# A change to a kernel

A Trainium2 kernel in raw Bass. Each change is traced through the code before it is run; then its result is given, and at the end why.

## The inputs

From the reference program:

~~~python
kernel_name = 'mk_xattn_ffn_d1_seqx_r4_268c5f'
~~~

The reference program's inputs, by name, type and shape:

~~~text
x: float32 [2, 1024, 256]
ctx_1024: float32 [2, 77, 256]
mask_BxSxS2_bk1: bool [2, 1024, 77]
L0_xattn_Wq: float32 [256, 1024]
L0_xattn_Wk: float32 [256, 1024]
L0_xattn_Wv: float32 [256, 1024]
L0_xattn_Wo: float32 [1024, 256]
L0_xattn_bo: float32 [256]
L0_ffn_w1: float32 [8, 704, 256]
L0_ffn_w2: float32 [8, 256, 704]
L0_ffn_w3: float32 [8, 704, 256]
L0_ffn_new_w1: float32 [1, 704, 256]
L0_ffn_new_w2: float32 [1, 256, 704]
L0_ffn_new_w3: float32 [1, 704, 256]
L0_ffn_gate_weight: float32 [8, 256]
L0_ffn_new_gate_weight: float32 [1, 256]
L0_ffn_gate_bias: float32 [1]
~~~

## The kernel

This version passes the check below. Parts that the changes do not touch are left out, as marked.

~~~python
from contextlib import ExitStack
import itertools
import numpy as np
import concourse.bass as bass
from concourse import mybir
F32, F16, BF16 = mybir.dt.float32, mybir.dt.float16, mybir.dt.bfloat16
I32, U32, U8 = mybir.dt.int32, mybir.dt.uint32, mybir.dt.uint8
ALU = mybir.AluOpType
ACT = mybir.ActivationFunctionType
AX = mybir.AxisListType
P = 128
B, N, D = 2, 1024, 256
T = B * N
J = 77
# ... lines 15 to 19 left out
PAIRS = HEADS // 2
PJ = 2 * J
KD = D // P
E9 = 9
HID = 704
HC = 6
HB = 2 * HID // P
HCUT = HID // P * P
NT = T // P
TPB = NT // B
NF = (2 * T - E9) // P + E9
TR = T + 2 * P
W13C = KD * 2 * HID
WC = W13C + HC * D
# ... lines 34 to 37 left out
NF2 = NF - NF1
FAR = 65536.0
QC = WC // 4
# ... lines 41 to 45 left out
C_ID, C_TRI, C_IOTA, C_LT, C_TOK, C_P = 0, 128, 256, 384, 465, 481
C_ALL = 483
def at_least(eng, sem, n):
    if n > 0:
        eng.wait_ge(sem, n)
def build(nc, x, ctxT, mask, wq, wk, wv, wo, bo, wt, gate, gbias, consts, out):
    with ExitStack() as ctx:
        def sb(name, shape, dt):
            return ctx.enter_context(nc.sbuf_tensor(name, shape, dt))
        def sem(name):
            return ctx.enter_context(nc.semaphore(name))
        def sems(name, n):
            return [sem(f"{name}{k}") for k in range(n)]
        acc = out
        xn2_rows = nc.dram_tensor("xn2_rows", [TR, D], F32, kind="Internal").ap()
        w_all = sb("w_all", [P, E9 * 2 * WC], F16)
        con = sb("con", [P, C_ALL], F32)
# ... lines 63 to 66 left out
        bo_b = sb("bo_b", [P, D], F32)
# ... lines 68 to 76 left out
        idx_all = sb("idx_all", [P, NF], U32)
        cw_all = sb("cw_all", [P, NF], F32)
        eid = sb("eid", [P, NF], I32)
# ... lines 80 to 82 left out
        ps = ctx.enter_context(nc.psum_tensor("ps", [P, 8, 512], F32))
# ... lines 84 to 90 left out
        LATE = EARLY * 2 * WC
# ... lines 92 to 102 left out
        assert o >= 2 * WC * 2, o
# ... lines 104 to 107 left out
        b_hi, o = lview(o, [B, NCH, D], F16)
        assert o <= (E9 - EARLY) * 2 * WC * 2, o
        o = 2 * WC * 2
# ... lines 111 to 119 left out
        b_lo, o = view(work, o, [B, NCH, D], F16)
        xrb, o = view(work, o, [2, D], F32)
        x1b, o = view(work, o, [2, D], F32)
        xn2b, o = view(work, o, [2, D], F32)
        xn2t, o = view(work, o, [KD, P], F32)
        ROUTE = o
        xbuf, o = view(work, o, [2, D], F32)
        xnb, o = view(work, o, [2, D], F32)
# ... lines 128 to 143 left out
        xg, o = view(work, o, [2, D], F32)
        xs, o = view(work, o, [2, 2 * D], F16)
        xt, o = view(work, o, [2, 2 * KD, P], F16)
        sg, o = view(work, o, [2, HID], F32)
        hs, o = view(work, o, [2, HB * P], F16)
        ht, o = view(work, o, [2, HB, P], F16)
        yb, o = view(work, o, [2, D], F32)
# ... lines 151 to 163 left out
        pro = w_all[:, 2 * WC:LATE]
# ... lines 165 to 172 left out
        wq_sb, o = pview(o, [INNER // P, D], F32)
        wk_sb, o = pview(o, [KD, INNER], F32)
        wv_sb, o = pview(o, [KD, INNER], F32)
        wo_sb, o = pview(o, [INNER // P, D], F32)
# ... lines 177 to 179 left out
        assert o <= 5 * 2 * WC * 2, o
        top_val = con[:, C_TRI:C_TRI + 2 * NT + 6]
        top_idx = con[:, C_TRI + 2 * NT + 6:C_TRI + 4 * NT + 12].bitcast(U32)
        held = con[:, C_TRI + 4 * NT + 12:C_TRI + 4 * NT + 12 + NF].bitcast(I32)
        assert 4 * NT + 12 + NF <= P
        x_all = w_all[:, 0:NT * D * 2].bitcast(F32).rearrange("p (i d) -> p i d", d=D)
        R = {}
# ... lines 187 to 199 left out
                R["ecmp"], _ = view(work, o, [NF2, E9], F32)
            if name == "u1":
                R["ueq2"], o2 = view(work, o, [2, NT, NF2], F16)
            R[name], o = view(work, o, shape, dt)
            o = (o + 3) // 4 * 4
        assert max(o, o2) <= ROUTE_END, (o, o2, ROUTE_END)
        con_in, bc_in, ctx_in, mask_in = (sem(n) for n in ("con_in", "bc_in", "ctx_in", "mask_in"))
        wk_in, wq_in, wv_in = sems("wk_in", 2), sems("wq_in", 4), sems("wv_in", 2)
        wo_in, xall_in, half_mm = sems("wo_in", 2), sems("xall_in", 3), sem("half_mm")
        setup = sem("setup")
        cpy = sem("cpy")
        mask_ok = sem("mask_ok")
        stats1, stat1_ok, rstd1 = sem("stats1"), sem("stat1_ok"), sem("rstd1")
        vz_ok, kv_mm, k_ok = (sem(n) for n in ("vz_ok", "kv_mm", "k_ok"))
        v_half = sems("v_half", 2)
        a_mm, a_hi_ok, a_lo_ok = sem("a_mm"), sem("a_hi_ok"), sem("a_lo_ok")
        b_mm, b_hi_ok, b_lo_ok = sem("b_mm"), sem("b_hi_ok"), sem("b_lo_ok")
        w_in = sems("w_in", SLOTS)
        w_sc_ok, w_hi_ok, w_lo_ok = sem("w_sc_ok"), sem("w_hi_ok"), sem("w_lo_ok")
        x_in, xr_in = sems("x_in", 2), sems("xr_in", 2)
        x1_out, xn2_out, xn2_late = sems("x1_out", 2), sems("xn2_out", 2), sems("xn2_late", 2)
        xn_ok, xt_mm, xh_ok, xl_ok, sc_mm = (sem(n) for n in ("xn_ok", "xt_mm", "xh_ok", "xl_ok", "sc_mm"))
        max_ok, sub_ok, exp_ok, sum_ok, rec_ok, norm_ok = (sem(n) for n in (
            "max_ok", "sub_ok", "exp_ok", "sum_ok", "rec_ok", "norm_ok"))
        pt_mm, ph_ok, pl_ok, out_mm, xb_ok, x1_ok = (sem(n) for n in ("pt_mm", "ph_ok", "pl_ok", "out_mm", "xb_ok", "x1_ok"))
        st_ok, mv_ok, ve_ok, rstd_ok, xn2_ok = (sem(n) for n in ("st_ok", "mv_ok", "ve_ok", "rstd_ok", "xn2_ok"))
        xn2t_mm, xn2t_ok, gate_mm, lg_ok = (sem(n) for n in ("xn2t_mm", "xn2t_ok", "gate_mm", "lg_ok"))
        rt = sem("rt")
        cut_ok, max8_ok = sem("cut_ok"), sem("max8_ok")
        x0_mm, x0h_ok, x0l_ok = sem("x0_mm"), sem("x0h_ok"), sem("x0l_ok")
        s16_ok, rank_mm, top_ok, sig_ok, v1_ok, u1_ok, v2_ok, map_mm, idx_ok, eid_ok, tab_ok, held_ok = (sem(n) for n in (
            "s16_ok", "rank_mm", "top_ok", "sig_ok", "v1_ok", "u1_ok", "v2_ok", "map_mm", "idx_ok", "eid_ok", "tab_ok", "held_ok"))
        zero_ok, zero_out, clear = sem("zero_ok"), sem("zero_out"), sem("clear")
        g_in, s_out = sems("g_in", 2), sems("s_out", 2)
        fxh_ok, fxl_ok, w13_mm, silu_ok, h_ok = (sem(n) for n in (
# ... lines 235 to 240 stand in the diff
        W_PRE = 4
        WARM, WARM_IDS, WARM_OUT = 40, 30, 16
        def on(s, lag):
            return 0 <= s - lag < NT
# ... lines 245 to 251 stand in the diff
            n = t // 2 + (t % 2)
            if t >= 0 and n > 0:
                eng.wait_ge(xt_in[t % 2], 16 * n)
        W_LAST = W_STEP + 2 * EARLY - W_PRE // 2
        def on_w(n):
            return W_STEP <= n < W_LAST
        def w_at(n):
            return W_PRE + 2 * (n - W_STEP)
        def w_place(c):
            if c < W_PRE:
                return 4 * EARLY - W_PRE + c
            return (c - W_PRE + 4) % (4 * EARLY - 4) if c < 4 * EARLY else c
        def w_chunk(c, plane):
            q = w_place(c)
            off = (q // 4) * 2 * WC + plane * WC + (q % 4) * QC
            return w_all[:, off:off + QC]
        def stored(eng, i):
            if i < 0:
                return
            if i < K1:
                eng.wait_ge(xn2_out[i % 2], 16 * (i // 2 + 1))
            else:
                eng.wait_ge(xn2_late[i % 2], 16 * ((i - K1) // 2 + 1))
        def head_col(h):
            return (h % 2 * PAIRS + h // 2) * J
        def chunk_heads(c, r):
            base = r * PAIRS * J
            lo, hi = max(c * P - base, 0), min((c + 1) * P - base, PAIRS * J)
            return range(lo // J, (hi - 1) // J + 1) if lo < hi else range(0)
        def b_bank(k):
            return ps[:, B_BANKS[k], :].rearrange("p (b d) -> p b d", b=B)
        K_BANKS, A_BANKS, V_BANKS = (4, 5, 6, 7), (0, 1, 2, 3), (4, 5, 6)
        B_CHUNKS, B_BANKS = (0, 5, 1, 6, 2, 8, 3, 7, 4, 9), (3, 4, 5, 6, 3, 4, 3, 4, 5, 6)
        RANK_BANK, ID_BANK, CW_BANK, X0_BANK = (0, 5), (1, 6), 5, 4
        WARM_BANK, WARM_LATE = 5, 2
        X_CUTS = (0, 2, 4, NT)
        S_CUTS = (0, 2, 4, 8, 12, NT)
        def rank_of(ph):
            n = (K1 if ph == 0 else NT) + 1
            return ps[:, RANK_BANK[ph], 0:n * E9].rearrange("p (i e) -> p i e", e=E9)
        def map_of(ph):
            if ph == 0:
                return [ps[:, ID_BANK[0], 0:NF1]] + [ps[:, CW_BANK, v * NF1:(v + 1) * NF1] for v in range(2)]
            return [ps[:, ID_BANK[1], v * NF2:(v + 1) * NF2] for v in range(3)]
        block = ctx.enter_context(nc.Block())
        @block.sync
        def _(sp):
# ... lines 299 to 310 left out
            for g in range(4):
# ... lines 312 to 315 left out
                if g == 1:
                    sp.dma_start(con[:], consts).then_inc(con_in, 16)
# ... lines 318 to 342 left out
            def load_xr(i):
                at_least(sp, x1_ok, i - 1)
                sp.dma_start(xrb[:, i % 2], xv[i]).then_inc(xr_in[i % 2], 16)
            def store_x1(i):
                sp.wait_ge(x1_ok, i + 1)
                sp.dma_start(acc[i * P:(i + 1) * P, :], x1b[:, i % 2]).then_inc(x1_out[i % 2], 16)
            def store_xn2(i):
                sp.wait_ge(xn2_ok, i + 1)
                landed = xn2_out[i % 2] if i < K1 else xn2_late[i % 2]
                sp.dma_start(xn2_rows[i * P:(i + 1) * P, :], xn2b[:, i % 2]).then_inc(landed, 16)
            def step(n):
                if on(n, -2) and n >= 0:
                    load_x(n + 2)
                if on(n, LAG_X1 + 1):
                    store_x1(n - LAG_X1 - 1)
                if on(n, LAG_G):
                    store_xn2(n - LAG_G)
                if on(n, 1):
                    load_xr(n - 1)
                if n == 1:
                    load_w(W_PRE - 1)
                if W_STEP <= n + 1 < W_LAST:
                    load_w(w_at(n + 1))
                    load_w(w_at(n + 1) + 1)
                if n == W_LAST:
                    load_w(4 * EARLY)
                    load_w(4 * EARLY + 1)
                if n == W_LAST + 1:
                    load_w(4 * EARLY + 2)
            for n in range(NT + 1):
                step(n)
            store_x1(NT - 3)
            store_xn2(NT - 4)
            store_x1(NT - 2)
            store_xn2(NT - 3)
            load_w(4 * EARLY + 3)
# ... lines 379 to 384 stand in the diff
            def turn_tokens(t):
                at_least(sp, w13_mm, 4 * (t - 1))
                sp.wait_ge(fxl_ok, t)
                sp.dma_start_transpose(out=xt[:, t % 2], in_=xs[:, t % 2]).then_inc(xt_in[t % 2], 16)
            def fstep(n):
                if n == -1:
                    sp.wait_ge(out_mm, NT)
                if n == 1:
                    sp.wait_ge(x1_ok, NT)
                    for k in range(2):
                        sp.wait_ge(x1_out[k], 16 * NT // 2)
                if onf(n, 1):
                    turn_hidden(n - 1)
                if onf(n, -2) and n > -2:
                    turn_tokens(n + 2)
                if n == -1:
                    store_xn2(NT - 1)
                    load_w(4 * E9 - 4)
                    load_w(4 * E9 - 3)
                if n == 0:
                    load_w(4 * E9 - 2)
                if n == 3:
                    load_w(4 * E9 - 1)
            for n in range(F_FIRST, F_LAST):
                fstep(n)
            for k in range(2):
                sp.wait_ge(s_out[k], 16 * (NF // 2))
        @block.tensor
        def _(pe):
            def head_values(w, m, bank):
                for k in range(KD):
                    mm = pe.matmul(ps[:, bank, 0:B * J], w[:, k, m * P:(m + 1) * P], ctx_sb[:, k, :],
                                   start=(k == 0), stop=(k == KD - 1))
                mm.then_inc(kv_mm, 1)
            def key_side(m):
                pe.wait_ge(k_ok, PAIRS if m >= 2 else m + 1)
                pe.wait_ge(wq_in[m // 2], 16)
                at_least(pe, a_lo_ok, 2 * m - 2)
                for k in range(KD):
                    for r in range(2):
                        rows = slice(r * DH, (r + 1) * DH)
                        mm = pe.matmul(ps[:, A_BANKS[2 * (m % 2) + r], k * B * J:(k + 1) * B * J],
                                       wq_sb[rows, m, k * P:(k + 1) * P], kt[rows, m, :], start=(k == 0),
                                       stop=(k == KD - 1), skip_group_check=True)
                        if k == KD - 1:
                            mm.then_inc(a_mm, 1)
# ... lines 431 to 441 left out
            def make_b(g):
# ... lines 443 to 449 left out
                for i in range(len(even)):
                    end = i == len(even) - 1
                    mm = b_product(*even[i], start=(i == 0), stop=(end and not rest))
                    if end:
                        mm.then_inc(half_mm if rest else b_mm, 1)
                    mm = b_product(*odd[i], start=(i == 0), stop=end)
                    if end:
                        mm.then_inc(b_mm, 1)
                if rest:
                    pe.wait_ge(half_mm, 1)
                    for i in range(len(rest)):
                        mm = b_product(*rest[i], stop=(i == len(rest) - 1))
                    mm.then_inc(b_mm, 1)
            def warm(n, bank):
                for _ in range(n):
                    pe.matmul(ps[:, bank, 0:P], onesb[:], onesb[:], start=True, stop=True)
# ... lines 466 to 472 left out
            def norm_turn(i):
# ... lines 474 to 476 left out
                for k in range(KD):
                    mm = pe.transpose(ps[:, 7, k * P:(k + 1) * P], xnb[:, i % 2, k * P:(k + 1) * P], con[:, C_ID:C_ID + P])
                mm.then_inc(xt_mm, 1)
            def scores(i):
# ... lines 481 to 483 left out
                for c, nh in enumerate(SC_H):
                    at_least(pe, sub_ok, 3 * i + (c - 2))
                    w = nh * J
                    dst = ps[:, c, 0:w]
                    pe.matmul(dst.rearrange("p (h j) -> p h j", j=J), idb[:],
                              maskf[:, i * J:(i + 1) * J].unsqueeze(1).to_broadcast([P, nh, J]), start=True, stop=False)
                    for k in range(KD):
                        for lhs, rhs in ((x_h, a_hi_f), (x_l, a_hi_f), (x_h, a_lo_f)):
                            col = b * HJ + k * B * HJ + h0 * J
                            mm = pe.matmul(dst, lhs[:, par, k, :], rhs[:, col:col + w], start=False,
                                           stop=(k == KD - 1 and rhs is a_lo_f))
                    mm.then_inc(sc_mm, 1)
                    h0 += nh
            def prob_turn(i):
                pe.wait_ge(norm_ok, i + 1)
                for g, c0 in enumerate((0, 4, 8)):
# ... lines 500 to 503 left out
                    for c in range(c0, min(c0 + 4, NCH)):
                        mm = pe.transpose(ps[:, 3 + g, (c % 4) * P:(c % 4 + 1) * P], ebuf[i % 2][:, c * P:(c + 1) * P],
                                          con[:, C_ID:C_ID + P])
                    mm.then_inc(pt_mm, 1)
            def project(i):
                b = i // TPB
                at_least(pe, x1_ok, i)
                for c in range(NCH):
                    if c % 4 == 0:
                        pe.wait_ge(pl_ok, 3 * i + c // 4 + 1)
                    for n, (lhs, rhs) in enumerate(((pt_h, b_hi_f), (pt_l, b_hi_f), (pt_h, b_lo_f))):
                        col = b * (NCH * D) + c * D
                        mm = pe.matmul(ps[:, 6, 0:D], lhs[:, c, :], rhs[:, col:col + D],
                                       start=(c == 0 and n == 0), stop=(c == NCH - 1 and n == 2))
                mm.then_inc(out_mm, 1)
            def gate_turn(i):
# ... lines 520 to 523 left out
                for k in range(KD):
                    mm = pe.transpose(ps[:, 7, k * P:(k + 1) * P], xn2b[:, i % 2, k * P:(k + 1) * P], con[:, C_ID:C_ID + P])
                mm.then_inc(xn2t_mm, 1)
            def gate_logits(i):
                pe.wait_ge(xn2t_ok, i + 1)
                for k in range(KD):
                    mm = pe.matmul(ps[:, 7, D:D + E9], xn2t[:, k, :], gate_sb[:, k, :],
                                   start=(k == 0), stop=(k == KD - 1))
                mm.then_inc(gate_mm, 1)
            def ranks(ph):
# ... lines 534 to 537 left out
                rank = ps[:, RANK_BANK[ph], 0:(n + 1) * E9]
                pe.matmul(rank, trib[:], s16.rearrange("p i e -> p (i e)"), start=True, stop=False, skip_group_check=True)
                for i in range(n):
                    mm = pe.matmul(rank[:, (i + 1) * E9:].rearrange("p (i e) -> p i e", e=E9), onesb[:],
                                   s16[:, i, :].unsqueeze(1).to_broadcast([P, n - i, E9]), start=False, stop=(i == n - 1),
                                   skip_group_check=True)
                mm.then_inc(rank_mm, 1)
            def first_ids():
                for q in range(2 * K1):
                    pe.wait_ge(v1_ok, q // K1 + 1)
                    mm = pe.matmul(map_of(0)[0], vhot1[:, q, :], R["u1"][:, q // K1, q % K1, 0, :],
                                   start=(q == 0), stop=(q == 2 * K1 - 1))
                mm.then_inc(map_mm, 1)
            def first_weights():
                pe.wait_ge(u1_ok, 1)
                for q in range(2 * K1):
                    mm = pe.matmul(ps[:, CW_BANK, 0:2 * NF1], vhot1[:, q, :],
                                   R["u1"][:, q // K1, q % K1, 1:3, :].rearrange("p v t -> p (v t)"),
                                   start=(q == 0), stop=(q == 2 * K1 - 1))
                mm.then_inc(map_mm, 1)
            def second_map():
                for q in range(2 * NT):
                    pe.wait_ge(v2_ok, q // 8 + 1)
                    hot = vhot2a[:, q, :] if q < V2 else vhot2b[:, q - V2, :]
                    mm = pe.matmul(ps[:, ID_BANK[1], 0:3 * NF2], hot, u2[:, q // NT, q % NT].rearrange("p v t -> p (v t)"),
                                   start=(q == 0), stop=(q == 2 * NT - 1))
                mm.then_inc(map_mm, 1)
# ... lines 565 to 592 left out
            def first_turn():
                pe.wait_ge(g_in[0], 16)
                pe.wait_ge(pl_ok, 3 * NT)
                for k in range(KD):
                    mm = pe.transpose(ps[:, X0_BANK, k * P:(k + 1) * P], xg[:, 0, k * P:(k + 1) * P], con[:, C_ID:C_ID + P])
                mm.then_inc(x0_mm, 1)
# ... lines 599 to 619 left out
            value_side(0)
            key_side(3)
            pe.wait_ge(con_in, 16)
            norm_turn(0)
            value_side(1)
            for m in range(4, PAIRS):
                key_side(m)
                value_side(m - 2)
            for m in (6, 7):
                value_side(m)
            pe.wait_ge(a_lo_ok, HEADS)
            pe.wait_ge(setup, 1)
            pe.wait_ge(mask_ok, 1)
            for n in range(NT):
                step(n)
            drain()
            def weights(off, n):
                return w_all[:, bass.ds(off, n)]
            def up(t, wbase, after_gates):
                if t == 0:
                    pe.wait_ge(x0l_ok, 1)
                else:
                    turned(pe, t)
                half = HID // 2
                for c in range(4):
                    if c < 2:
                        at_least(pe, silu_ok, 2 * t + (c - 1))
                    else:
                        at_least(pe, h_ok, 2 * t + (c - 3))
                    for k in range(KD):
                        for n, (block, pl) in enumerate(((k, 0), (KD + k, 0), (k, 1))):
                            off = pl * WC + k * 2 * HID + c * half
                            mm = pe.matmul(ps[:, c, 0:half], xt[:, t % 2, block, :], weights(wbase + off, half),
                                           start=(k == 0 and n == 0), stop=(k == KD - 1 and n == 2))
                    mm.then_inc(w13_mm, 1)
                    if c == 1:
# ... lines 656 to 669 stand in the diff
            eids = {0: expert(0)}
            def next_expert(t):
                if t < NF:
                    eids[t] = expert(t)
            pe.wait_ge(w_lo_ok, 4 * EARLY)
            for s in range(NF + 2):
                if s < NF:
                    if s < 8:
                        pe.wait_ge(w_lo_ok, eids[s] * 4 + 4)
                    elif s == 8:
                        pe.wait_ge(w_lo_ok, 4 * E9)
                    up(s, eids[s] * (2 * WC), lambda: next_expert(s + 1))
                if s == 0:
                    gate_turn(NT - 1)
                    gate_logits(NT - 1)
                if s == 2:
                    pe.wait_ge(lg_ok, NT)
                    first_weights()
                if s == 3:
                    ranks(1)
                if s == 10:
# ... lines 691 to 696 stand in the diff
                act.wait_ge(a_mm, h + 1)
                act.activation(a_hi[:, :, :, head_col(h):head_col(h) + J],
                               ps[:, A_BANKS[h % 4], 0:KD * B * J].rearrange("p (k b j) -> p k b j", k=KD, b=B),
                               ACT.Copy).then_inc(a_hi_ok, 1)
            def v_even(m):
                rows, j0 = slice(0, DH), head_col(2 * m)
                act.wait_ge(kv_mm, PAIRS + m + 1)
                act.activation(vz[rows, m % 3, :, j0:j0 + J],
                               ps[rows, V_BANKS[m % 3], 0:B * J].rearrange("p (b j) -> p b j", b=B),
                               ACT.Copy).then_inc(v_half[0], 1)
            for m in range(PAIRS):
                act.wait_ge(kv_mm, m + 1)
                act.activation(kt[:, m, :], ps[:, K_BANKS[m % 4], 0:B * J], ACT.Copy).then_inc(k_ok, 1)
            def b_high(g):
                act.wait_ge(b_mm, 2 * g + 2)
                for k in (2 * g, 2 * g + 1):
                    act.activation(b_hi[:, :, B_CHUNKS[k], :], b_bank(k), ACT.Copy, scale=SP_B).then_inc(b_hi_ok, 1)
            def normalise(i):
                at_least(act, x_in[i % 2], (i // 2) * 16)
                at_least(act, xt_mm, i - 1)
                act.wait_ge(rstd1, 4 * sum(i >= c for c in S_CUTS[:-1]))
                src = x_all[:, i] if i < 2 else xbuf[:, i % 2]
                act.activation(xnb[:, i % 2], src, ACT.Identity, bias=nmr_all[:, i:i + 1],
                               scale=rstd_all[:, i:i + 1]).then_inc(xn_ok, 1)
            def w_high(c):
                act.wait_ge(w_in[c % SLOTS], c // SLOTS * 16 + 16)
                act.activation(stage[:, c % SLOTS, :], stage[:, c % SLOTS, :], ACT.Copy, scale=SP_W).then_inc(w_sc_ok, 1)
                act.wait_ge(w_sc_ok, c + 1)
                act.activation(w_chunk(c, 0), stage[:, c % SLOTS, :], ACT.Copy).then_inc(w_hi_ok, 1)
            def w_direct(c):
                act.wait_ge(w_in[c % SLOTS], c // SLOTS * 16 + 16)
                act.activation(w_chunk(c, 0), stage[:, c % SLOTS, :], ACT.Copy, scale=SP_W).then_inc(w_hi_ok, 1)
            def x_high(i):
                act.wait_ge(xt_mm, i + 1)
                at_least(act, sc_mm, 3 * (i - 1))
                act.activation(x_h[:, i % 2], ps[:, 7, 0:D].rearrange("p (k t) -> p k t", k=KD), ACT.Copy).then_inc(xh_ok, 1)
# ... lines 733 to 735 left out
            def p_high(i):
                at_least(act, out_mm, i)
                for g, (c0, c1) in enumerate(((0, 4), (4, 8), (8, 10))):
                    act.wait_ge(pt_mm, 3 * i + g + 1)
                    act.activation(pt_h[:, c0:c1, :], ps[:, 3 + g, 0:(c1 - c0) * P].rearrange("p (c t) -> p c t", t=P),
                                   ACT.Copy, scale=SP_P).then_inc(ph_ok, 1)
            def gate_copy(i):
                act.wait_ge(xn2t_mm, i + 1)
                at_least(act, gate_mm, i)
                act.activation(xn2t, ps[:, 7, 0:D].rearrange("p (k t) -> p k t", k=KD), ACT.Copy).then_inc(xn2t_ok, 1)
# ... lines 746 to 789 left out
            def first_high():
                act.wait_ge(x0_mm, 1)
                act.activation(xt[:, 0, 0:KD, :], ps[:, X0_BANK, 0:D].rearrange("p (k t) -> p k t", k=KD),
                               ACT.Copy).then_inc(x0h_ok, 1)
# ... lines 794 to 797 left out
            for m in range(3):
                key_pair(m)
            v_even(0)
            normalise(0)
            key_pair(3)
            v_even(1)
            normalise(1)
            x_high(0)
            for m in range(4, PAIRS):
                key_pair(m)
                v_even(m - 2)
            for m in (6, 7):
                v_even(m)
            for n in range(NT):
                step(n)
            act.wait_ge(sc_mm, 3 * NT)
            p_high(NT - 2)
            gate_copy(NT - LAG_G)
            w_direct(4 * EARLY)
            p_high(NT - 1)
            gate_copy(NT + 1 - LAG_G)
            w_direct(4 * EARLY + 1)
            first_high()
            gate_copy(NT - 3)
            w_direct(4 * EARLY + 2)
            def fx_high(t):
                turned(act, t - 2)
                act.wait_ge(g_in[t % 2], (t // 2) * 16 + 16)
                act.activation(xs[:, t % 2, 0:D], xg[:, t % 2], ACT.Copy).then_inc(fxh_ok, 1)
            def silu(t):
                at_least(act, hl_ok, t - 1)
                for c in range(2):
                    act.wait_ge(w13_mm, 4 * t + c + 1)
                    act.activation(sg[:, t % 2, c * HID // 2:(c + 1) * HID // 2], ps[:, c, 0:HID // 2], ACT.Silu,
                                   scale=1.0 / SP_W).then_inc(silu_ok, 1)
            def h_high(t):
# ... lines 834 to 844 stand in the diff
                    fx_high(n + 2)
                if n == -1:
                    gate_copy(NT - 2)
                    w_direct(4 * EARLY + 3)
                    act.wait_ge(out_mm, NT)
                if n == 4:
                    w_direct(4 * E9 - 1)
                if n == 1:
                    sigmoids()
                if onf(n, 0):
                    silu(n)
                if n == 0:
                    gate_copy(NT - 1)
                if n == 3:
                    act.wait_ge(tab_ok, 1)
                    for k in range(2):
                        act.wait_ge(x1_out[k], 16 * NT // 2)
                    stored(act, NT - 2)
                    stored(act, NT - 1)
                if n == NF1 + 3:
                    act.wait_ge(tab_ok, 2)
                if onf(n, 3):
                    weigh(n - 3)
                if n == 2:
                    act.wait_ge(map_mm, 2)
                    w_direct(4 * E9 - 4)
                    w_direct(4 * E9 - 3)
                if n == 3:
                    w_direct(4 * E9 - 2)
            for n in range(F_FIRST, F_LAST):
                fstep(n)
        @block.vector
        def _(dve):
            dve.memset(onesb[:], 1.0)
            dve.memset(xn2t, 0.0).then_inc(zero_ok, 1)
            dve.memset(ebuf[0][:, HJ:HJP], 0.0)
# ... lines 881 to 883 left out
            def v_odd(m):
                rows, j0 = slice(DH, P), head_col(2 * m + 1)
                dve.wait_ge(kv_mm, PAIRS + m + 1)
                dve.tensor_copy(vz[rows, m % 3, :, j0:j0 + J],
                                ps[rows, V_BANKS[m % 3], 0:B * J].rearrange("p (b j) -> p b j", b=B)).then_inc(v_half[1], 1)
            def b_low(g):
                for k in (2 * g, 2 * g + 1):
                    c = B_CHUNKS[k]
                    dve.wait_ge(b_hi_ok, k + 1)
                    dve.scalar_tensor_tensor(out=b_lo[:, :, c, :], in0=b_bank(k), scalar=SP_B, in1=b_hi[:, :, c, :],
                                             op0=ALU.mult, op1=ALU.subtract).then_inc(b_lo_ok, 1)
# ... lines 895 to 902 left out
            def a_low(m):
                for h in (2 * m, 2 * m + 1):
                    dve.wait_ge(a_hi_ok, h + 1)
                    src = ps[:, A_BANKS[h % 4], 0:KD * B * J].rearrange("p (k b j) -> p k b j", k=KD, b=B)
                    cols = slice(head_col(h), head_col(h) + J)
                    dve.tensor_tensor(a_lo[:, :, :, cols], src, a_hi[:, :, :, cols], ALU.subtract).then_inc(a_lo_ok, 1)
# ... lines 909 to 911 left out
            def x_low(i):
                dve.wait_ge(xh_ok, i + 1)
                dve.tensor_tensor(x_l[:, i % 2], ps[:, 7, 0:D].rearrange("p (k t) -> p k t", k=KD), x_h[:, i % 2],
                                  ALU.subtract).then_inc(xl_ok, 1)
            def score_banks():
                h0 = 0
                for c, nh in enumerate(SC_H):
                    yield h0, nh, ps[:, c, 0:nh * J].rearrange("p (h j) -> p h j", j=J)
                    h0 += nh
            def maxima(i):
                for c, (h0, nh, src) in enumerate(score_banks()):
                    dve.wait_ge(sc_mm, 3 * i + (c + 1))
                    dve.tensor_reduce(mx[:, i % 2, h0:h0 + nh], src, AX.X, ALU.max).then_inc(max_ok, 1)
            def shift(i):
                at_least(dve, pt_mm, 3 * (i - 1))
                for c, (h0, nh, src) in enumerate(score_banks()):
                    dve.wait_ge(max_ok, 3 * i + (c + 1))
                    dve.tensor_tensor(ebuf[i % 2][:, h0 * J:(h0 + nh) * J].rearrange("p (h j) -> p h j", j=J), src,
                                      mx[:, i % 2, h0:h0 + nh].unsqueeze(2).to_broadcast([P, nh, J]),
                                      ALU.subtract).then_inc(sub_ok, 1)
# ... lines 932 to 938 left out
            def p_low(i):
                for g, (c0, c1) in enumerate(((0, 4), (4, 8), (8, 10))):
                    dve.wait_ge(ph_ok, 3 * i + g + 1)
                    dve.scalar_tensor_tensor(out=pt_l[:, c0:c1, :],
                                             in0=ps[:, 3 + g, 0:(c1 - c0) * P].rearrange("p (c t) -> p c t", t=P),
                                             scalar=SP_P, in1=pt_h[:, c0:c1, :], op0=ALU.mult,
                                             op1=ALU.subtract).then_inc(pl_ok, 1)
            def residual(i):
# ... lines 947 to 950 left out
                dve.scalar_tensor_tensor(out=x1b[:, i % 2], in0=ps[:, 6, 0:D], scalar=1.0 / (SP_P * SP_B),
# ... lines 952 to 960 left out
            def normalise2(i):
# ... lines 962 to 964 left out
                dve.tensor_scalar(xn2b[:, i % 2], x1b[:, i % 2], mv2[:, i % 2, 0:1], rstd2[:, i % 2], ALU.subtract,
                                  ALU.mult).then_inc(xn2_ok, 1)
            def logits(i):
                dve.wait_ge(gate_mm, i + 1)
                dve.tensor_tensor(lg[:, i, :], ps[:, 7, D:D + E9], gb_b[:], ALU.add).then_inc(lg_ok, 1)
# ... lines 970 to 978 left out
            def w_rest(c):
                dve.wait_ge(w_lo_ok, c)
                dve.wait_ge(w_hi_ok, c + 1)
                dve.scalar_tensor_tensor(out=w_chunk(c, 1), in0=stage[:, c % SLOTS, :], scalar=SP_W, in1=w_chunk(c, 0),
                                         op0=ALU.mult, op1=ALU.subtract).then_inc(w_lo_ok, 1)
# ... lines 984 to 989 left out
            lt = con[:, C_LT:C_LT + E9 * E9].rearrange("p (a b) -> p a b", b=E9)
            def by_expert(a, n):
                return a.unsqueeze(1).to_broadcast([P, n, E9])
            def experts_of(ph):
                lo, hi = (0, K1) if ph == 0 else (K1, NT)
                n = hi - lo
                oh, s16 = r["oh"][:, :, lo:hi], r["s16a"] if ph == 0 else r["s16b"]
                idx = top_idx[:, 0:2 * NT].rearrange("p (i k) -> p k i", k=2)[:, :, lo:hi]
                dve.wait_ge(top_ok, hi)
                for k in range(2):
                    ins = dve.tensor_tensor(oh[:, k], by_expert(con[:, C_IOTA:C_IOTA + E9], n),
                                            idx[:, k].unsqueeze(2).to_broadcast([P, n, E9]), ALU.is_equal)
                link(ins)
                dve.tensor_tensor(s16[:, 0:hi, :], r["oh"][:, 0, 0:hi], r["oh"][:, 1, 0:hi], ALU.add).then_inc(s16_ok, 1)
            def tiles_of(total):
# ... lines 1005 to 1009 left out
                link(dve.tensor_tensor(r["cex"], r["cin"], r["ntl"], ALU.subtract))
# ... lines 1011 to 1024 left out
            def tile_value(out, hot, v, n, nf):
                val = r["val"][:, v - 1, :, 0:n] if v else con[:, C_TOK:C_TOK + n].unsqueeze(1).to_broadcast([P, 2, n])
# ... lines 1027 to 1046 left out
            def rows_of(ph):
# ... lines 1048 to 1050 left out
                for odd in range(2):
                    ins = dve.tensor_scalar(r["pad"][:, odd:n:2], tab[0][:, odd:n:2], 0.0, con[:, C_P + odd:C_P + odd + 1],
# ... lines 1053 to 1056 left out
                link(dve.tensor_tensor(r["ecmp"][:, 0:n], con[:, C_IOTA:C_IOTA + n].unsqueeze(2).to_broadcast([P, n, E9]),
# ... lines 1058 to 1065 left out
            def shares():
# ... lines 1067 to 1073 left out
                link(dve.tensor_tensor(v2, r["cwv"], v1, ALU.subtract))
# ... lines 1075 to 1081 left out
            def second_counts():
                rank = rank_of(1)
                dve.wait_ge(rank_mm, 2)
                link(dve.tensor_tensor(r["g128"], r["lim"], r["first"], ALU.subtract))
                link(dve.tensor_tensor(r["cnt"], rank[:, NT, :], r["g128"], ALU.subtract))
                tiles_of(dve.tensor_scalar(r["cnti"], r["cnt"], float(P - 1), None, ALU.add))
                link(dve.scalar_tensor_tensor(out=r["first"], in0=r["cex"], scalar=float(P), in1=r["g128"], op0=ALU.mult,
                                              op1=ALU.subtract))
# ... lines 1090 to 1143 left out
            def first_low():
                dve.wait_ge(x0h_ok, 1)
                dve.tensor_tensor(xt[:, 0, KD:2 * KD, :], ps[:, X0_BANK, 0:D].rearrange("p (k t) -> p k t", k=KD),
                                  xt[:, 0, 0:KD, :], ALU.subtract).then_inc(x0l_ok, 1)
# ... lines 1148 to 1178 left out
                pick(NT - 3)
                w_rest(4 * EARLY + 1)
            dve.wait_ge(vz_ok, 1)
            for m in range(3):
                a_low(m)
            v_odd(0)
            a_low(3)
            v_odd(1)
            x_low(0)
            for m in range(4, PAIRS):
                a_low(m)
                v_odd(m - 2)
            for m in (6, 7):
                v_odd(m)
            dve.wait_ge(xall_in[1], 16)
            stats1_of(2, 4)
            aggregate1(1)
            for n in range(NT):
                step(n)
            drain()
            def first_shares():
                shares()
                link(tile_value(r["u1"][:, :, :, 1, :], ueq1, 1, K1, NF1))
                tile_value(r["u1"][:, :, :, 2, :], ueq1, 2, K1, NF1).then_inc(u1_ok, 1)
            def fx_low(t):
                dve.wait_ge(fxh_ok, t)
                dve.tensor_tensor(xs[:, t % 2, D:2 * D], xg[:, t % 2], xs[:, t % 2, 0:D], ALU.subtract).then_inc(fxl_ok, 1)
            def hidden(t):
                for c in range(2):
                    cols = slice(c * HID // 2, (c + 1) * HID // 2)
                    dve.wait_ge(silu_ok, 2 * t + c + 1)
                    dve.wait_ge(w13_mm, 4 * t + c + 3)
                    dve.scalar_tensor_tensor(out=sg[:, t % 2, cols], in0=ps[:, 2 + c, 0:HID // 2], scalar=1.0 / SP_W,
                                             in1=sg[:, t % 2, cols], op0=ALU.mult, op1=ALU.mult).then_inc(h_ok, 1)
            def h_low(t):
                dve.wait_ge(hh_ok, t + 1)
# ... lines 1215 to 1221 stand in the diff
                    tile_weights(0)
                if onf(n, -2) and n > -2:
                    fx_low(n + 2)
                if n == -1:
                    w_rest(4 * EARLY + 2)
                    normalise2(NT - 1)
                    logits(NT - 2)
                    pick(NT - 2)
                    w_rest(4 * EARLY + 3)
                if n == 4:
                    w_rest(4 * E9 - 1)
                if onf(n, 0):
                    hidden(n)
                if n == 0:
                    logits(NT - 1)
                    pick(NT - 1)
                    experts_of(1)
                if n == 1:
                    first_shares()
                if n == 2:
                    w_rest(4 * E9 - 4)
                    w_rest(4 * E9 - 3)
                if n == 3:
                    w_rest(4 * E9 - 2)
                    second_counts()
                if n == 4:
                    second_slots()
                if n == 5:
                    link(tile_hot(r["ueq2"], NT, NF2))
                    tile_value(u2[:, :, :, 0, :], r["ueq2"], 0, NT, NF2)
                if n == 6:
                    for v in range(1, 3):
                        tile_value(u2[:, :, :, v, :], r["ueq2"], v, NT, NF2)
                if n == 7:
                    for k in range(2):
                        dve.wait_ge(x1_out[k], 16 * NT // 2)
# ... lines 1258 to 1269 left out
        @block.gpsimd
        def _(pool):
# ... lines 1272 to 1282 left out
            pool.tensor_copy(idb[:], con[:, C_ID:C_ID + P])
            pool.tensor_copy(trib[:], con[:, C_TRI:C_TRI + P])
            pool.tensor_copy(iota16[:], con[:, C_IOTA:C_IOTA + P]).then_inc(setup, 1)
# ... lines 1286 to 1290 left out
            def w_low(c):
                pool.wait_ge(w_hi_ok, c + 1)
                pool.tensor_tensor(w_chunk(c, 1), stage[:, c % SLOTS, :], w_chunk(c, 0), ALU.subtract).then_inc(w_lo_ok, 1)
# ... lines 1294 to 1312 left out
                if n == 0:
                    w_low(0)
                    w_low(1)
                if on(n, 1):
                    norm(n - 1)
                if n == 1:
                    w_low(2)
                    rstd_first(2)
                    w_low(W_PRE - 1)
                if n in (5, 9):
                    rstd_first(n // 4 + 2)
                if on_w(n):
                    w_low(w_at(n))
                if on(n, LAG_X1):
                    rstd(n - LAG_X1)
            for n in range(NT + 1):
                step(n)
            bias(NT - 1)
            pool.wait_ge(idx_ok, 1)
            pool.wait_ge(zero_out, 64)
            pool.wait_ge(pt_mm, 3 * NT)
            stored(pool, K1 - 2)
            stored(pool, K1 - 1)
            def gather(t):
                at_least(pool, g_in[t % 2], (t // 2) * 16)
                if t == 2:
                    pool.wait_ge(x0_mm, 1)
                at_least(pool, fxl_ok, t - 2)
                pool.indirect_dma_start(out=xg[:, t % 2], out_offset=None, in_=xn2_rows[0:K1 * P, :] if t < NF1 else xn2_rows,
                                        in_offset=bass.IndirectOffsetOnAxis(ap=idx_all[:, t:t + 1], axis=0)
                                        ).then_inc(g_in[t % 2], 16)
            def held_by(t):
                if t < 3 or t == NF1 or t >= NF:
                    return None
                pool.wait_ge(held_ok, 1 if t < NF1 else 2)
                return pool.value_load(held[0:1, t:t + 1], min_val=0, max_val=16)
# ... lines 1349 to 1360 stand in the diff
            def fstep(n):
                if n == 4:
                    for k in range(2):
                        pool.wait_ge(x1_out[k], 16 * NT // 2)
                if onf(n, 4):
                    scatter(n - 4, more.pop(n - 4, None))
                    more[n - 3] = held_by(n - 3)
                if n + 3 == NF1:
                    pool.wait_ge(idx_ok, 2)
                    stored(pool, NT - 2)
                    stored(pool, NT - 1)
                if n == -1:
                    rstd(NT - 2)
                    rstd(NT - 1)
                if onf(n, -3):
                    gather(n + 3)
            for n in range(F_FIRST, F_LAST):
                fstep(n)
def shape_constants():
    c = np.zeros((P, C_ALL), np.float32)
    p = np.arange(P)
    c[:, C_ID:C_ID + P] = np.eye(P)
    c[:, C_TRI:C_TRI + P] = p[:, None] < p[None, :]
    c[:, C_IOTA:C_IOTA + P] = p[None, :]
    c[:, C_LT:C_LT + E9 * E9] = (np.arange(E9)[None, :] <= np.arange(E9)[:, None]).reshape(-1)
    c[:, C_TOK:C_TOK + NT] = np.arange(NT)[None, :] * P + p[:, None] - T
    c[:, C_P] = p
    c[:, C_P + 1] = p + P
    return c
def kernel(**inputs):
    import concourse.bacc as bacc
    from concourse.bass_utils import run_bass_kernel_spmd
    a = {k: np.asarray(v) for k, v in inputs.items()}
    w1 = np.concatenate([a["L0_ffn_w1"], a["L0_ffn_new_w1"]])
    w2 = np.concatenate([a["L0_ffn_w2"], a["L0_ffn_new_w2"]])
    w3 = np.concatenate([a["L0_ffn_w3"], a["L0_ffn_new_w3"]])
    w13 = np.concatenate([w1, w3], axis=1).reshape(E9, 2 * HID, KD, P).transpose(0, 3, 2, 1).reshape(E9, P, W13C)
    w2t = np.concatenate([w2.transpose(0, 2, 1), w2.transpose(0, 2, 1)[:, HCUT:HID]], axis=1)
    w2t = w2t.reshape(E9, HC, P, D).transpose(0, 2, 1, 3).reshape(E9, P, HC * D)
    arrays = {
        "x": a["x"].reshape(T, D),
        "ctxT": a["ctx_1024"].reshape(B * J, D).T,
# ... lines 1403 to 1419 left out
    out = nc.dram_tensor("out_rows", (TR, D), F32, kind="ExternalOutput").ap()
    build(nc, *args, out)
    r = run_bass_kernel_spmd(nc, [ins], core_ids=[0])
    return r.results[0]["out_rows"][:T].reshape(B, N, D)
~~~

## The check

Each version is built for the chip and then run in the instruction-level simulator with its race detector on. The run must end, and the outputs must be finite and agree with the reference within bounds. A version can fail by a data race, a semaphore race, a deadlock, NaN or inf, wrong values, a read of memory that it has not written, or a refusal by the build. The simulator fills memory that was never written with NaN and refuses most reads of bytes that still belong to an earlier tile.

## Change 1, to the kernel above

~~~diff
--- before.py
+++ after.py
@@ -235,6 +235,7 @@
             "fxh_ok", "fxl_ok", "w13_mm", "silu_ok", "h_ok"))
         hh_ok, hl_ok, w2_mm, y_ok = (sem(n) for n in ("hh_ok", "hl_ok", "w2_mm", "y_ok"))
         xt_in, ht_in = sems("xt_in", 2), sems("ht_in", 2)
+        end_mm, endh_ok, endl_ok = sem("end_mm"), sem("endh_ok"), sem("endl_ok")
         xv = x.rearrange("(i p) d -> i p d", p=P)
         LAG_OUT, LAG_X1, LAG_XN2, LAG_G = 2, 3, 4, 5
         W_STEP = 2
@@ -245,7 +246,8 @@
         def cap(n):
             return min(n, NT)
         F_FIRST, F_LAST = -3, NF + 5
-        Y_BANKS = (7, 4)
+        Y_BANKS, END_BANKS, T_END = (7, 4), (5, 6), NF - 1
+        end_lo = xt[:, T_END % 2, 0, :]
         def onf(s, lag):
             return 0 <= s - lag < NF
         def turned(eng, t):
@@ -379,6 +381,8 @@
             store_x1(NT - 1)
             store_xn2(NT - 2)
             def turn_hidden(t):
+                if t == T_END:
+                    return
                 at_least(sp, w2_mm, t - 1)
                 sp.wait_ge(hl_ok, t + 1)
                 sp.dma_start_transpose(out=ht[:, t % 2], in_=hs[:, t % 2]).then_inc(ht_in[t % 2], 16)
@@ -656,14 +660,28 @@
                         after_gates()
             def down(t, wbase):
                 at_least(pe, y_ok, t - 1)
-                pe.wait_ge(ht_in[t % 2], (t // 2) * 16 + 16)
+                if t == T_END:
+                    pe.wait_ge(endh_ok, 3)
+                    pe.wait_ge(endl_ok, 2)
+                else:
+                    pe.wait_ge(ht_in[t % 2], (t // 2) * 16 + 16)
                 for c in range(HC):
                     terms = ((c, 0), (HC + c, 0), (c, 1)) if c < HC - 1 else ((c, 0), (c, 1))
+                    if t == T_END and c == HC - 1:
+                        terms = ((c, 0), (None, 0), (c, 1))
                     for n, (block, pl) in enumerate(terms):
-                        mm = pe.matmul(ps[:, Y_BANKS[t % 2], 0:D], ht[:, t % 2, block, :],
-                                       weights(wbase + (pl * WC + W13C + c * D), D),
-                                       start=(c == 0 and n == 0), stop=(c == HC - 1 and n == 1))
+                        lhs = end_lo if block is None else ht[:, t % 2, block, :]
+                        mm = pe.matmul(ps[:, Y_BANKS[t % 2], 0:D], lhs, weights(wbase + (pl * WC + W13C + c * D), D),
+                                       start=(c == 0 and n == 0), stop=(c == HC - 1 and n == len(terms) - 1))
                 mm.then_inc(w2_mm, 1)
+            def end_turn():
+                pe.wait_ge(h_ok, 2 * NF)
+                for g, blocks in enumerate((range(4), range(4, HC))):
+                    for c in blocks:
+                        w = min(P, HID - c * P)
+                        mm = pe.transpose(ps[0:w, END_BANKS[g], (c % 4) * P:(c % 4 + 1) * P],
+                                          sg[:, T_END % 2, c * P:c * P + w], con[:, C_ID:C_ID + P])
+                    mm.then_inc(end_mm, 1)
             def expert(t):
                 pe.wait_ge(eid_ok, 1 if t < NF1 else 2)
                 return pe.value_load(eid[0:1, t:t + 1], min_val=0, max_val=E9 - 1)
@@ -691,6 +709,8 @@
                     second_map()
                 if s >= 2:
                     down(s - 2, eids.pop(s - 2) * (2 * WC))
+                if s == T_END:
+                    end_turn()
         @block.scalar
         def _(act):
             def a_high(h):
@@ -834,11 +854,24 @@
                 at_least(act, ht_in[t % 2], (t // 2) * 16)
                 act.wait_ge(h_ok, 2 * t + 2)
                 act.activation(hs[:, t % 2, 0:HID], sg[:, t % 2], ACT.Copy).then_inc(hh_ok, 1)
+            def end_high(g):
+                act.wait_ge(end_mm, g + 1)
+                src = ps[:, END_BANKS[g], :].rearrange("p (c t) -> p c t", t=P)
+                if g == 0:
+                    act.activation(ht[:, T_END % 2, 0:4, :], src, ACT.Copy).then_inc(endh_ok, 1)
+                else:
+                    act.activation(ht[:, T_END % 2, 4, :], src[:, 0, :], ACT.Copy).then_inc(endh_ok, 1)
+                    act.activation(ht[0:P // 2, T_END % 2, 5, :], src[0:P // 2, 1, :], ACT.Copy).then_inc(endh_ok, 1)
             def weigh(t):
                 act.wait_ge(w2_mm, t + 1)
                 at_least(act, s_out[t % 2], (t // 2) * 16)
                 act.activation(yb[:, t % 2], ps[:, Y_BANKS[t % 2], 0:D], ACT.Copy, scale=cw_all[:, t:t + 1]).then_inc(y_ok, 1)
             def fstep(n):
+                if n == T_END + 1:
+                    weigh(n - 3)
+                    for g in range(2):
+                        end_high(g)
+                    return
                 if onf(n, 1):
                     h_high(n - 1)
                 if onf(n, -2) and n > -2:
@@ -1215,7 +1248,25 @@
                 dve.tensor_tensor(hs[:, t % 2, HID:HC * P], sg[:, t % 2, HCUT:HID], hs[:, t % 2, HCUT:HID], ALU.subtract)
                 dve.tensor_tensor(hs[:, t % 2, HC * P:HB * P], sg[:, t % 2, 0:HCUT], hs[:, t % 2, 0:HCUT],
                                   ALU.subtract).then_inc(hl_ok, 1)
+            def end_low(g):
+                src = ps[:, END_BANKS[g], :].rearrange("p (c t) -> p c t", t=P)
+                hi = ht[:, T_END % 2]
+                if g == 0:
+                    dve.wait_ge(end_mm, 1)
+                    dve.memset(hi[P // 2:P, 5, :], 0.0)
+                    dve.memset(end_lo[P // 2:P, :], 0.0)
+                    dve.wait_ge(endh_ok, 1)
+                    dve.tensor_tensor(hi[:, HC:HC + 4, :], src, hi[:, 0:4, :], ALU.subtract).then_inc(endl_ok, 1)
+                else:
+                    dve.wait_ge(endh_ok, 2)
+                    dve.tensor_tensor(hi[:, HC + 4, :], src[:, 0, :], hi[:, 4, :], ALU.subtract)
+                    dve.wait_ge(endh_ok, 3)
+                    dve.tensor_tensor(end_lo[0:P // 2, :], src[0:P // 2, 1, :], hi[0:P // 2, 5, :], ALU.subtract).then_inc(endl_ok, 1)
             def fstep(n):
+                if n == T_END + 1:
+                    for g in range(2):
+                        end_low(g)
+                    return
                 if onf(n, 1):
                     h_low(n - 1)
                 if n == 3:
@@ -1349,12 +1400,12 @@
             def scatter(t, more):
                 landed = (t + 1) // 2 * 16
                 at_least(pool, s_out[t % 2], (t // 2) * 16)
-                pool.wait_ge(y_ok, t + 1)
                 if more is None:
                     at_least(pool, s_out[1 - t % 2], landed)
                 else:
                     pool.wait_ge(s_out[1 - t % 2], more + (landed - 16))
                     pool.sem_inc(clear, 1)
+                pool.wait_ge(y_ok, t + 1)
                 pool.indirect_dma_start(out=acc, out_offset=bass.IndirectOffsetOnAxis(ap=idx_all[:, t:t + 1], axis=0),
                                         in_=yb[:, t % 2], in_offset=None, compute_op=ALU.add).then_inc(s_out[t % 2], 16)
             more = {}
~~~

### Trace

1. Hunks in order.
 - Three semaphores are added: `end_mm`, `endh_ok`, `endl_ok`.
 - `END_BANKS` (5, 6), `T_END = NF - 1` and `end_lo = xt[:, T_END % 2, 0, :]` are added.
 - `turn_hidden` returns early at T_END, so the last DMA transpose of `hs` goes away.
 - `down` takes new waits and a new term list at T_END, and `end_turn` transposes `sg` on the PE into banks 5 and 6.
 - `s == T_END` calls `end_turn` after `down`.
 - ACT gains `end_high` and an early return at `n == T_END + 1`; DVE gains `end_low` and the same return.
 - `scatter` moves its `y_ok` wait below the `s_out` waits.

2. Numbers. T = 2048, so NF = 4087 // 128 + 9 = 31 + 9 = 40. T_END = 39, with slot 1. HC = 6, HB = 11, HCUT = 640. The last hidden chunk has 704 - 640 = 64 columns. The `xt` view is made above the line that defines `end_lo`, so the name exists.

3. Which work do the early returns drop? On ACT at n = 40 the printed calls would be `h_high(39)` and `weigh(37)`. `onf(40, -2)` and `onf(40, 0)` are false. The new branch keeps `weigh(37)`. On DVE the printed call is `h_low(39)`. Part of the DVE step is left out. The wait `n == NF1 + 3` would be dropped only for NF1 = 37, and NF1 is not printed.

4. Do the counts left behind starve anyone? `h_high(39)`, `h_low(39)` and `turn_hidden(39)` disappear together. `down(38)` waits `ht_in[0]` for 19·16 + 16 = 320, which the twenty even tiles supply. `silu(39)` needs `hl_ok` 38. `turn_hidden(38)` needs `hl_ok` 39, given by `h_low(38)`. No printed line needs `hl_ok` 40 or the twentieth `ht_in[1]`.

5. Can the PE deadlock? At s = 39 the order is `up(39)`, `down(37)`, `end_turn`. `end_turn` waits `h_ok` 80. `hidden(39)` at DVE n = 39 needs `silu_ok` 80 and `w13_mm` up to 160, and `up(39)` is already issued. At s = 40, `down(38)` wants `y_ok` 37. At s = 41, `down(39)` wants `y_ok` 38, from `weigh(37)`, which ACT issues before `end_high`. It then wants `endh_ok` 3 and `endl_ok` 2. ACT supplies 1 + 2 and DVE 1 + 1. The chain has no cycle.

6. Transposes. For c = 0..3, bank 5 takes columns 0..511. For c = 4, bank 6 takes columns 0..127. For c = 5, w = 64 gives `ps[0:64, 6, 128:256]` from `sg[:, 1, 640:704]`. Input and output are fp32, and the identity `C_ID` lies below the reused `C_TRI` columns. The Trainium skill's PSUM page lets a transpose write its input dtype. Every later read, `src[:, 0, :]` and `src[0:P // 2, 1, :]` included, falls inside written bytes.

7. Are banks 5 and 6 free? Their late users are `ranks(1)`, `first_weights` and `second_map`. The printed reader `second_counts` runs at DVE n = 3. `h_ok` 80 comes from a DVE instruction some 36 steps later, and itself follows ACT's `silu_ok`. Y banks are 7 and 4, so there is no overlap there.

8. Is slot 1 of `ht` still being read by `down(37)`? ACT writes only after `weigh(37)`, whose `act.wait_ge(w2_mm, t + 1)` means 38. DVE's memset of `hi[64:128, 5, :]` waits `end_mm` 1, posted by a PE instruction after `down(37)`; TensorE matmuls complete in program order. `end_lo` is block 0 of `xt` slot 1, last read by `up(39)`, also ahead of `end_mm` on the PE. Both reuses are safe.

9. Arithmetic. The weight chunk 5 holds w2 rows 640..703 twice. Block 5 is now the high part in partitions 0..63 and zero in 64..127. `end_lo` has the low part in 0..63 and zero above. The terms give hi·W, lo·W and hi·Wlo; only the tiny lo·Wlo of the old chunk drops. Low blocks 6..9 and 10 match `HC + c`. `len(terms) - 1` is 2 here and 1 for other tiles, so one `stop` remains. Values hold.

10. Is every byte of the last matmul produced before its read? The memsets and the `HC + 4` subtract have no increment, but the later DVE subtract posts `endl_ok` 2. The VectorE queue is strict FIFO, and the older `h_low` relies on the same form. ACT posts all three of its writes. Each `tensor_tensor` has one PSUM and one SBUF input. The operands are legal.

11. Now the bank sharing of ACT and DVE. For g = 0, DVE's `dve.wait_ge(endh_ok, 1)` follows ACT's only read of bank 5. For g = 1, ACT issues two reads of bank 6: `src[:, 0, :]`, posting 2, then `src[0:P // 2, 1, :]`, posting 3. DVE reads `src[:, 0, :]` after `dve.wait_ge(endh_ok, 2)` only. Can DVE's read overlap ACT's second? Both touch bank 6 in partitions 0..63, quadrants 0 and 1. Nothing orders them: the wait for 3 stands after DVE's subtract, and ACT waits for nothing between its two activations.

12. Does the overlap matter when both only read? The Trainium skill's PSUM page counts ScalarE read against VectorE read in one bank × quadrant as a collision, disjoint columns included, with wrong data returned. The older `v_even` and `v_odd` read one bank together, but in rows 0..63 and 64..127, hence different quadrants. `p_low`, `a_low` and `b_low` follow the ACT read of their own bank.

13. How likely is the overlap in time? By the PSUM rows of the VectorE page, DVE's g = 0 subtract of 512 columns takes near (120 + 512)/0.96 = 658 ns after `endh_ok` 1. ACT's two 128-column reads take about 2·(172 + 128)/1.2 = 500 ns. ACT may therefore finish first on a typical schedule, so an observed-time check could miss it. An ordering check of bank use would not.

14. The scatter. `y_ok` is still waited on before the DMA that reads `yb`. The `s_out` waits concern earlier Pool DMAs and do not depend on `y_ok`, so neither thresholds nor increments change, and `clear` still gets one increment per call.

15. Weighing. Counts, values, reuse and operands close. One fault remains: bank 6 read by ACT for `endh_ok` 3 beside DVE's read released at 2. It is unordered on paper though timing tends to separate it, and a detector that ignores two reads would let the version through. The forecast is a PSUM bank conflict, with real doubt.

Verdict before the run: it fails with a data race (chance of passing: 48 in 100).

### Result

The version failed with a data race.

~~~text
PsumBankConflict: PSUM bank conflict (core 0): DVE READ(ps) and the earlier Activation READ(ps) both use PSUM bank 6, partitions 0-31, and nothing orders them: the earlier instruction is Activation instruction #419 and engine DVE is only synchronized with Activation instructions through #418.
Prior Instruction I-12533 : ACT Activation out=[dt.float16@work_set+10752:[[18664, 64], [1, 128]]] in=[dt.float32@ps_set+3200:[[4096, 64], [1, 128]], 0, 1, 0] func=ActivationFunctionType.Copy  update:S[endh_ok]++1
Current Instruction I-14081 : DVE TensorTensor wait:S[endh_ok]>=2 out=[dt.float16@work_set+11392:[[18664, 128], [1, 128]]] in=[dt.float32@ps_set+3072:[[4096, 128], [1, 128]], dt.float16@work_set+10624:[[18664, 128], [1, 128]]] op=AluOpType.subtract 
~~~

## Trying a fix

Step 11 found this fault. ACT #419 is the `endh_ok` 3 activation, reading `src[0:P // 2, 1, :]` of bank 6; DVE's subtract into `HC + 4` waits for `endh_ok` 2, so it is synchronized through #418 only. The wait for 3 has to stand before both subtracts of g = 1.

~~~diff
--- before.py
+++ after.py
@@ -1259,7 +1259,6 @@
                     dve.tensor_tensor(hi[:, HC:HC + 4, :], src, hi[:, 0:4, :], ALU.subtract).then_inc(endl_ok, 1)
                 else:
-                    dve.wait_ge(endh_ok, 2)
+                    dve.wait_ge(endh_ok, 3)
                     dve.tensor_tensor(hi[:, HC + 4, :], src[:, 0, :], hi[:, 4, :], ALU.subtract)
-                    dve.wait_ge(endh_ok, 3)
                     dve.tensor_tensor(end_lo[0:P // 2, :], src[0:P // 2, 1, :], hi[0:P // 2, 5, :], ALU.subtract).then_inc(endl_ok, 1)
             def fstep(n):
~~~

With the wait for 3 first, both ACT reads of bank 6 precede both DVE reads, and bank 5 is already ordered by `endh_ok` 1. ACT waits for nothing from DVE between its activations, so no deadlock arises, and no count changes. What remains is a fault hidden behind the first: the unposted memsets and `HC + 4` subtract rely on the later `endl_ok` increment, as `h_low` does, and left-out lines may use banks 5 or 6. Chance of passing: 86 in 100.

The patched version passed the check.

The run confirms that the wait for 3 before both subtracts satisfies the check; the patched version was not run on a chip. The patch cures the fault and keeps the whole change. It gives up only the overlap of DVE's first bank 6 subtract with ACT's second read, which was the fault itself. The forecast's concern about left-out users of banks 5 and 6 brought no failure.

## Why change 1 failed

The PSUM page of the Trainium skill supplies the rule: ScalarE and VectorE must not access one bank × quadrant at once, reads of disjoint columns included. Before the change no printed line had both engines read such a chunk in bank 6: the last hidden tile was turned by a DMA, from `hs` to `ht`.

A chip is exposed too: when such reads overlap, the page reports `PSUM_COLLISION` and wrong data. Whether they overlap here was not run.

The trace in hindsight. The forecast was right. Step 11 decided it: "DVE reads `src[:, 0, :]` after `dve.wait_ge(endh_ok, 2)` only". Step 12 supplied the rule for two reads.

Step 14 is false: "`clear` still gets one increment per call". `pool.sem_inc(clear, 1)` stands only in the `else` branch, so a call with `more` None gives none. The move of the `y_ok` wait leaves that unchanged.

Step 7 rests partly on left-out lines, since the readers of `map_of(1)` in bank 6 are not printed. Step 3 left the unprinted `NF1` open. The patched version passed with both as they were.

The result settles the doubt of steps 13 and 15: the checker objects to unordered reads. The 658 ns and 500 ns recount, but they order nothing.

To carry over. When ScalarE and VectorE share a PSUM bank in steps, check that every access of one engine is ordered against every access of the other to the same bank and quadrant, reads of other columns included. A wait for the access that produced the operand need not cover the others.
